# A change to a kernel

A Trainium2 kernel in raw Bass. Each change is traced through the code before it is run; then its result is given, and at the end why.

## The inputs

From the reference program:

~~~python
kernel_name = 'mk_audio_tower_d2_tok_audfeat256_r4_0c0dd4'
~~~

The reference program's inputs, by name, type and shape:

~~~text
x: float32 [64, 375, 16]
L0_tok_W: float32 [64, 256]
L0_tok_b: float32 [64]
L0_tok_gamma: float32 [64]
L0_tok_beta: float32 [64]
L0_attn_Wq: float32 [64, 64]
L0_attn_Wk: float32 [32, 64]
L0_attn_Wv: float32 [32, 64]
L0_attn_Wo: float32 [64, 64]
L0_ffn_gate_w: float32 [64, 8]
L0_ffn_gate_b: float32 [8]
L0_ffn_W1: float32 [8, 64, 128]
L0_ffn_b1: float32 [8, 128]
L0_ffn_W2: float32 [8, 128, 64]
L0_ffn_b2: float32 [8, 64]
L1_attn_x_mix: float32 [6, 64]
L1_attn_W_r: float32 [64, 64]
L1_attn_W_k: float32 [64, 64]
L1_attn_W_v: float32 [64, 64]
L1_attn_W_o: float32 [64, 64]
L1_attn_A_w: float32 [64, 64]
L1_attn_B_w: float32 [64, 64]
L1_attn_b_w: float32 [64]
L1_attn_A_a: float32 [64, 64]
L1_attn_B_a: float32 [64, 64]
L1_attn_b_a: float32 [64]
L1_attn_A_g: float32 [64, 128]
L1_attn_B_g: float32 [128, 64]
L1_attn_k_k: float32 [64]
L1_attn_k_a: float32 [64]
L1_attn_r_k: float32 [64]
L1_attn_gn_w: float32 [64]
L1_attn_gn_b: float32 [64]
L1_ffn_route_id: int32 [64]
L1_ffn_Wi: float32 [128, 64]
L1_ffn_bi: float32 [128]
L1_ffn_Wr: float32 [2, 16, 128, 128]
L1_ffn_br: float32 [2, 16, 128]
L1_ffn_Ws: float32 [2, 1, 128, 128]
L1_ffn_bs: float32 [2, 1, 128]
L1_ffn_Wo: float32 [64, 128]
L1_ffn_bo: float32 [64]
~~~

## The kernel

This version passes the check below. Parts that the changes do not touch are left out, as marked.

~~~python
import numpy as np
import concourse.bass as bass
from concourse import mybir
from contextlib import ExitStack
B, S_IN, F_IN = 64, 375, 16
PATCH, STRIDE, D = 16, 8, 64
T = (S_IN - PATCH) // STRIDE + 1
NH, NKV, HD = 8, 4, 8
E, HID = 8, 128
NR = 16
NL = 2
C = 4
PP = B // 2 // C
W = PP * T
LEVELS = (2, 4, 8, 16)
GT = 120
GROUPS_OF_TOKENS = W // GT
RT = 2 * GROUPS_OF_TOKENS
DECAY = -0.6065306597126334
SS_SCALE = 2.0 ** 20
NEG = -1.0e30
GROUPS = [
    [("tokA", 64), ("tokB", 64), ("mean", 128), ("cent", 128), ("vecs", 36)],
    [("wq", 128), ("wqr", 128), ("wk", 128), ("wkr", 128), ("wv", 2 * NKV * HD), ("cosq", T), ("sinq", T),
     ("cosk", T), ("sink", T), ("headmask", NH), ("identf", 128), ("wo", 128)],
    [("gw", 2 * E), ("gb", E), ("desc", E), ("b1", E), ("w1", E * HID), ("w2", E * D), ("b2", 128)],
    [("Wr", 128), ("Wk", 128), ("Wvf", 128), ("Aw", 128), ("Bw", 128), ("Aa", 128), ("Ba", 128),
     ("Ag", 128), ("Bg", 64), ("Wo", 128), ("reset", W), ("mask4", 4 * T), ("maskL", T), ("negm1", T),
     ("negm1T", T), ("eye2", 2 * T), ("levels", len(LEVELS) * 2 * T), ("row32", 1)],
    [("Wi", 128), ("Ws", NL * 128), ("WoT", 64), ("Rb", NL * 128)],
]
COL, GROUP_OF, N_CONST = {}, {}, 0
GROUP_RANGE = []
# ... lines 34 to 40 left out
VECS = ["tok_b", "gamma", "beta", "b_w", "b_a", "k_k", "k_a", "r_k", "gn_w", "gn_b", "bi", "bo",
        "eps_ln", "eps_gn", "zero", "ten_ln2", "mix0", "mix1", "mix2", "mix3", "mix4", "mix5", "eidx", "shared",
        "cw_mid", "cw_low", "rb_mid", "rb_low", "feat0", "feat1", "tok0", "tok1", "tok", "early0", "early1"]
H_, N_ = 0, W
def slot(i):
    return i * W
ATT_, Q_, KX_, PB_ = W, 5 * W, 6 * W, 14 * W
VD_ = PB_ + 1024
PT_ = VD_ + PP * 2 * NKV * 18
XT_ = PT_ + 1024
CH = T + 1
MIXED = ("wq", "wqr", "wk")
PH, HW = PP // 2, W // 2
CW_PARTS = ((0, 0, GT), (2, 0, GT), (1, 0, HW - GT), (1, HW - GT, GT))
HG = NH // 2
UNITS = PP // 2
HA = 4
M4_, L_, TT_, U_, Y_ = slot(11), slot(9), slot(3), slot(19), slot(3)
KR_ = slot(1)
X_, VT_, LT_, TB_, SA_ = ((slot(5), slot(7)), (slot(1), slot(17)), (slot(10), slot(15)),
                               (slot(5), slot(7)), (slot(5), slot(19)))
WG1_ = slot(19) + PP * D
ARENA = WG1_ + 2 * PP * 128
CW_ = slot(13) + 160
G_ = (slot(6), slot(17))
SEMS = """rb_steps r_steps g_steps cst0 cst1 cst2 cst3 cst4 cst_bf ids psum0 init oneka rb_split
r_id r_oh wsI wsum
tok_mm tok_y h0 ln_xc ln_sq ln_var ln_log ln_rs ln_out
q_mm q_mul q_sum k_mm k_mul k_sum kx_lo kx v_mm vd s_mm s_max s_sub s_exp pt_mm pt_ev pv_mm o_rec att
attT_mm attT wo_mm h1
gate_mm g_sub g_exp cw cwT_mm c_hi c_r c_mid cwT b2_mm b2_add
hid_mm gelu y_mm cwb_mm cwb y_mul acc
wmix delta xi xa xi_late rk_mm rk vw_mm vw aw_mm aw_aa aw_sg ab_mm ab g_hid g_sig gg_mm gg cs ep em kk0 kk_sq kk_mm kk_cl kk_ln kk_rs
kk bt0 bt tk kp kt kr1 krr krb bon0 bon_mm bon vt_mm vt vd_hi
m_mm m_ev lv1 tt1 ltb ttb lt32 sab x_mm x_ev t_mm t_ev u_mm u_ev y_mm2 y_ev z_mm z_ev w_mm sa o_mm o_ev
gn_a bonb gn_g ro_mm h3 f_mm f_relu r_mm r_relu fo_mm fo out_done""".split()
LNS = ["lt", "l1", "l2", "l3", "gn", "l4"]
SEMS += [f"x{c}" for c in range(C)] + [f"wg{l}_{c}" for l in range(NL) for c in range(C)]
LAG = 2
def schedule():
    order = []
    def stage(*steps):
        for name, i in steps:
            order.extend((name, i, c) for c in range(C))
    def norm(k):
        stage(("mean", k), ("var", k))
    stage(("tok", 0))
    norm(0)
# ... lines 89 to 107 left out
    order.append(("top2", 0, 0))
    stage(("hid", 0), ("hid", 1), ("cwT", 0), ("cw2", 0), ("b2", 0), ("cb", 0), ("y", 0))
    for i in range(1, E):
        stage(("cb", i))
# ... lines 112 to 130 left out
ORDER = schedule()
COUNT = {}
for _name, _i, _c in ORDER:
    COUNT[_name, _i, _c] = 1 + sum(1 for key in COUNT if key[0] == _name)
def audio_tower(nc, xT, consts, masks_bf, route, wr, out):
    fp32, bf16, i32 = mybir.dt.float32, mybir.dt.bfloat16, mybir.dt.int32
    ALU, ACT, AX = mybir.AluOpType, mybir.ActivationFunctionType, mybir.AxisListType
    ctx = ExitStack()
    with ctx:
        def sb(name, shape, dt):
            return ctx.enter_context(nc.sbuf_tensor(name, shape, dt))
        sem = {n: ctx.enter_context(nc.semaphore(n)) for n in SEMS}
        K = sb("K", [128, N_CONST], fp32)
        KB = sb("KB", [128, 128 + T + E * 128], bf16)
# ... lines 145 to 154 left out
        PS = ctx.enter_context(nc.psum_tensor("PS", [128, 2 * C, 512], fp32))
        def k(name, lo=0, hi=None, p0=0, p1=128):
            o, w = COL[name]
            return K[p0:p1, o + lo:o + (w if hi is None else hi)]
        def vec(name):
            o = COL["vecs"][0] + VECS.index(name)
            return K[:, o:o + 1]
        def a(c, off, n=W, p0=0, p1=128):
            return arena[p0:p1, c, off:off + n]
        def pair(ap, t=T):
            return ap.rearrange("q (p t) -> q p t", t=t)
        def bank(c, b, n=W, lo=0, p0=0, p1=128):
            return PS[p0:p1, 2 * c + b, lo:lo + n]
        def twin(c, lo=0):
            return PS[:, 2 * c:2 * c + 2, lo:lo + HW]
        def both(c, n=W):
            return PS[:, 2 * c:2 * c + 2, 0:n]
        def over_pairs(ap, n=PP):
            return ap.unsqueeze(1).broadcast_to([ap.shape[0], n, ap.shape[1]])
        def half(c, off, j, lo, n, rows=T):
            return arena[64 * j:64 * j + rows, c, off + lo:off + lo + n]
        def halves(ap):
            return ap.rearrange("q (b w) -> q b w", b=2)
        def to_bank(c, b, n, j, i, rows):
            return PS[64 * j:64 * j + rows, 2 * c + b, n * i:n * i + n]
        def kr(c):
            return a(c, KR_, 2 * W).rearrange("q (p u t) -> q p u t", u=2, t=T)
        def m2(c):
            return a(c, M4_, 4 * W).rearrange("q (p u t) -> q p u t", u=4, t=T)[:, :, 2, :]
        def values_of(c, hh):
            vd = a(c, VD_, PP * 2 * NKV * 18, 64 * hh, 64 * hh + 64).rearrange("q (x u) -> q x u", u=18)
            source = bank(c, 0, 512, 0, 64 * hh, 64 * hh + 64).rearrange("q (x d) -> q x d", d=HD)
            return vd[:, :, 9 * hh:9 * hh + HD], source
        def gate(r, n=C * RT * E):
            return a(0, slot(14) + C * RT * E * r, n)
        def part_bf(c, i):
            return a(c, slot(i), W // 2).bitcast(bf16)
        rtmp = a(0, ARENA - 4 * B, 4 * B, 0, 1).rearrange("q (r b) -> q r b", b=B)
        identb, maskb, selb = KB[:, 0:128], KB[:, 128:128 + T], KB[:, 128 + T:]
        LN_EXP = "natural_log_exp_and_others"
        NORM_SLOTS = {p: (slot(2), slot(3)) for p in LNS}
# ... lines 196 to 198 left out
        def _(sp):
            def load_consts(g):
                lo, hi = GROUP_RANGE[g]
                sp.dma_start(K[:, lo:hi], consts[:, lo:hi]).then_inc(sem[f"cst{g}"], 16)
            load_consts(0)
            for c in range(C):
                sp.dma_start(a(c, XT_, 2 * PP * CH), xT[:, c, :]).then_inc(sem[f"x{c}"], 16)
            sp.dma_start(rid[:], route[0:1, :]).then_inc(sem["ids"], 16)
            sp.dma_start(ridb[:], route[0:1, :].broadcast_to([3 * (NR + 1), B])).then_inc(sem["ids"], 16)
            load_consts(1)
            sp.dma_start(KB[:], masks_bf).then_inc(sem["cst_bf"], 16)
            for g in (4, 2, 3):
                load_consts(g)
            sp.wait_ge(sem["r_id"], 1)
            for l in range(NL):
                for c in range(C):
                    if l == 1:
                        sp.wait_ge(sem["h1"], c + 1)
                    for j in range(2):
                        for i in range(PP):
                            b = 32 * j + PP * c + i
                            e = sp.value_load(ride[0:1, b:b + 1], min_val=0, max_val=NR)
                            n = PP * j + i
                            dst = WG0[:, 2 * PP * c + n, :] if l == 0 else a(c, WG1_ + 128 * n, 128)
                            sp.dma_start(dst, wr[:, bass.ds(e * 128 + l * (NR + 1) * 128, 128)]).then_inc(
                                sem[f"wg{l}_{c}"], 16)
            for c in range(C):
                sp.wait_ge(sem["fo"], c + 1)
                sp.dma_start(out[:, c * W:(c + 1) * W], a(c, slot(6))).then_inc(sem["out_done"], 16)
            sp.wait_ge(sem["out_done"], 16 * C)
# ... lines 229 to 241 left out
            def shared_plus_identity():
                pool.wait_ge(sem["cst4"], 16)
                pool.wait_ge(sem["cst1"], 16)
                for l in range(NL):
                    ws = k("Ws", 128 * l, 128 * l + 128)
                    g.tensor_tensor(ws, ws, k("identf"), ALU.add).then_inc(sem["wsI"], 1)
            def add_shared(l, c):
                pool.wait_ge(sem["wsI"], l + 1)
                pool.wait_ge(sem[f"wg{l}_{c}"], 16 * 2 * PP)
                w = WG0[:, 2 * PP * c:2 * PP * (c + 1), :] if l == 0 else a(c, WG1_, 2 * PP * 128).rearrange(
                    "q (b n) -> q b n", n=128)
                shared = k("Ws", 128 * l, 128 * l + 128).unsqueeze(1).broadcast_to([128, 2 * PP, 128])
                g.tensor_tensor(w, w, shared, ALU.add).then_inc(sem["wsum"], 1)
# ... lines 255 to 304 left out
        def _(act):
            s = nc.scalar
            loaded = [None]
            def tables(name):
                if loaded[0] != name:
                    s.preload_act_table_set(name)
                    loaded[0] = name
            tables(LN_EXP)
            act.wait_ge(sem["cst0"], 16)
            for name, i, c in ORDER:
                n = COUNT[name, i, c]
                if name == "tok":
                    act.wait_ge(sem["tok_mm"], n)
                    s.activation(a(c, H_), bank(c, 0), ACT.Identity, bias=vec("tok_b")).then_inc(sem["tok_y"], 1)
                elif name == "mean":
                    sq = NORM_SLOTS[LNS[i]][1]
                    act.wait_ge(sem["ln_xc"], n)
                    if LNS[i] == "gn":
                        s.activation(a(c, sq), bank(c, 0), ACT.Square).then_inc(sem["ln_sq"], 1)
                    else:
                        s.activation(halves(a(c, sq)), twin(c), ACT.Square).then_inc(sem["ln_sq"], 1)
                elif name == "var":
                    sq = NORM_SLOTS[LNS[i]][1]
                    tables(LN_EXP)
                    act.wait_ge(sem["ln_var"], n)
                    if LNS[i] == "gn":
                        s.activation(a(c, sq), bank(c, 1), ACT.Ln, bias=vec("eps_gn")).then_inc(sem["ln_log"], 1)
                    else:
                        s.activation(halves(a(c, sq)), twin(c, HW), ACT.Ln, bias=vec("eps_ln")).then_inc(sem["ln_log"], 1)
                    act.wait_ge(sem["ln_log"], n)
                    s.activation(a(c, sq), a(c, sq), ACT.Exp, scale=-0.5).then_inc(sem["ln_rs"], 1)
                elif name == "kx":
                    act.wait_ge(sem["k_sum"], COUNT["k", 0, c])
# ... lines 338 to 363 left out
                elif name == "cwT":
                    act.wait_ge(sem["cwT_mm"], n)
                    s.copy(part_bf(c, 10), bank(c, 1)).then_inc(sem["c_hi"], 1)
                elif name == "cw2":
                    act.wait_ge(sem["c_r"], n)
                    s.copy(part_bf(c, 11), a(c, slot(5))).then_inc(sem["c_mid"], 1)
                elif name == "hid":
                    tables("gelu_and_others")
# ... lines 372 to 374 left out
                elif name == "cb":
                    act.wait_ge(sem["cwb_mm"], n)
                    s.copy(a(c, slot(8 + i % 2)), bank(c, 1)).then_inc(sem["cwb"], 1)
                elif name == "mixes":
# ... lines 379 to 386 left out
                elif name == "vw":
                    tables("sigmoid_and_others")
                    act.wait_ge(sem["vw_mm"], n)
                    s.copy(halves(a(c, slot(11))), twin(c))
                    s.activation(halves(a(c, slot(12))), twin(c, HW), ACT.Tanh).then_inc(sem["vw"], 1)
                    act.wait_ge(sem["kk0"], n)
                    s.activation(a(c, slot(4)), a(c, slot(3)), ACT.Square).then_inc(sem["kk_sq"], 1)
                elif name == "aw":
                    tables("sigmoid_and_others")
                    act.wait_ge(sem["aw_aa"], n)
                    s.activation(halves(a(c, slot(14))), twin(c, HW), ACT.Sigmoid, bias=vec("b_w")).then_inc(sem["aw_sg"], 1)
                elif name == "ab":
                    tables("sigmoid_and_others")
                    act.wait_ge(sem["ab_mm"], n)
                    s.activation(a(c, slot(15)), bank(c, 0), ACT.Sigmoid, bias=vec("b_a")).then_inc(sem["ab"], 1)
                elif name == "gh":
# ... lines 403 to 468 left out
        def _(dve):
# ... lines 470 to 503 left out
            def mixed_weights():
                dve.wait_ge(sem["cst3"], 16)
                dve.wait_ge(sem["q_mm"], C)
                dve.wait_ge(sem["k_mm"], C)
                for m, (name, u) in enumerate((("Wr", 0), ("Wk", 2), ("Aw", 1))):
                    v.tensor_scalar(k(MIXED[m]), k(name), vec(f"mix{u}"), None, ALU.mult).then_inc(sem["wmix"], 1)
            route_ids()
            small = RT * E
            for name, i, c in ORDER:
                n = COUNT[name, i, c]
                if name == "var":
                    out_, sq = NORM_SLOTS[LNS[i]]
                    dst = out_ if LNS[i] in ("lt", "gn") else N_
                    dve.wait_ge(sem["ln_rs"], n)
                    if LNS[i] == "gn":
                        v.tensor_tensor(a(c, dst), bank(c, 0), a(c, sq), ALU.mult).then_inc(sem["ln_out"], 1)
                    else:
                        v.tensor_tensor(halves(a(c, dst)), twin(c), halves(a(c, sq)), ALU.mult).then_inc(sem["ln_out"], 1)
                    if LNS[i] == "lt":
                        dve.wait_ge(sem["ln_out"], n)
# ... lines 524 to 538 left out
                elif name in ("q", "k"):
# ... lines 540 to 542 left out
                    dve.wait_ge(sem[f"{name}_mm"], n)
                    for to, lo, angle in ((d0, 0, f"cos{name}"), (d1, HW, f"sin{name}")):
                        last = v.tensor_tensor(
                            a(c, to).rearrange("q (b p t) -> q b p t", b=2, t=T),
                            twin(c, lo).rearrange("q b (p t) -> q b p t", t=T),
                            k(angle).unsqueeze(1).unsqueeze(1).broadcast_to([128, 2, PH, T]), ALU.mult)
                    last.then_inc(sem[f"{name}_mul"], 1)
# ... lines 550 to 583 left out
                    def step(instruction):
                        steps[0] += 1
                        instruction.then_inc(sem["g_steps"], 1)
                        dve.wait_ge(sem["g_steps"], steps[0])
                    def rows(r):
                        return gate(r).rearrange("q (r e) -> q r e", e=E)
                    def chunks(ap):
                        return ap.rearrange("q (c p e) -> q c p e", c=C, e=E)
                    def wide(ap):
                        return ap.unsqueeze(2).broadcast_to([128, C * RT, E])
# ... lines 594 to 617 left out
                        def thrice(r):
                            return gate(r)[:, cc * small:(cc + 1) * small].rearrange(
                                "q (p e) -> q p e", e=E).unsqueeze(2).broadcast_to([128, RT, 3, E])
                        v.tensor_tensor(a(cc, CW_, 3 * small).rearrange("q (p r e) -> q p r e", r=3, e=E), thrice(1),
                                        thrice(0), ALU.mult).then_inc(sem["cw"], 1)
                elif name == "cwT":
                    dve.wait_ge(sem["c_hi"], n)
                    v.scalar_tensor_tensor(out=a(c, slot(5)), in0=part_bf(c, 10), scalar=vec("cw_mid"), in1=bank(c, 1),
                                           op0=ALU.mult, op1=ALU.add).then_inc(sem["c_r"], 1)
                elif name == "cw2":
                    dve.wait_ge(sem["c_mid"], n)
                    v.scalar_tensor_tensor(out=part_bf(c, 12), in0=part_bf(c, 11), scalar=vec("cw_low"),
                                           in1=a(c, slot(5)), op0=ALU.mult, op1=ALU.add).then_inc(sem["cwT"], 1)
                elif name == "b2":
                    dve.wait_ge(sem["b2_mm"], n)
                    v.tensor_tensor(a(c, H_), a(c, H_), bank(c, 0), ALU.add).then_inc(sem["b2_add"], 1)
                elif name == "y":
# ... lines 635 to 646 left out
                elif name == "aw":
                    dve.wait_ge(sem["aw_mm"], n)
                    v.tensor_copy(halves(a(c, slot(13))), twin(c)).then_inc(sem["aw_aa"], 1)
                    dve.wait_ge(sem["aw_sg"], n)
# ... lines 651 to 664 left out
                elif name == "kk":
                    dve.wait_ge(sem["kk_mm"], n)
                    v.tensor_scalar(a(c, slot(4)), bank(c, 1), float(D), 1e-24, ALU.mult,
                                    ALU.max).then_inc(sem["kk_cl"], 1)
# ... lines 669 to 678 left out
                elif name == "bon":
                    dve.wait_ge(sem["bon_mm"], n)
                    v.scalar_tensor_tensor(out=a(c, slot(8)), in0=bank(c, 1), scalar=float(D), in1=a(c, slot(11)),
                                           op0=ALU.mult, op1=ALU.mult).then_inc(sem["bon"], 1)
                elif name == "m":
                    dve.wait_ge(sem["m_mm"], n)
                    src = PS[:, 2 * c:2 * c + 2, 0:10 * T].rearrange("q b (i u) -> q b i u", u=5 * T)
                    m4 = a(c, M4_ + i * 2 * W, 2 * W).rearrange("q (b i u) -> q b i u", b=2, u=4 * T)
                    lm = a(c, L_ + i * (W // 2), W // 2).rearrange("q (b i u) -> q b i u", b=2, u=T)
                    v.tensor_tensor(m4, src[:, :, :, 0:4 * T],
                                    k("mask4").unsqueeze(1).unsqueeze(1).broadcast_to([128, 2, 2, 4 * T]),
                                    ALU.mult)
                    v.tensor_tensor(lm, src[:, :, :, 4 * T:5 * T],
                                    k("maskL").unsqueeze(1).unsqueeze(1).broadcast_to([128, 2, 2, T]),
                                    ALU.mult).then_inc(sem["m_ev"], 1)
                elif name == "lx":
                    dve.wait_ge(sem["x_mm"], n)
                    x = a(c, X_[0], 2 * (X_[1] - X_[0])).rearrange("q (j w) -> q j w", j=2)[:, :, 0:W]
                    level = k("levels", 2 * i * T, 2 * (i + 1) * T).rearrange("q (j t) -> q j t", j=2)
                    v.tensor_tensor(x.rearrange("q j (p t) -> q j p t", t=T),
                                    pair(bank(c, 0)).unsqueeze(1).broadcast_to([128, 2, PP, T]),
                                    level.unsqueeze(2).broadcast_to([128, 2, PP, T]), ALU.mult).then_inc(sem["x_ev"], 1)
                elif name == "lt":
                    dve.wait_ge(sem["t_mm"], n)
                    if i < len(LEVELS) - 1:
                        tt = halves(a(c, TT_, 2 * W))
                        v.tensor_tensor(tt, tt, both(c), ALU.subtract).then_inc(sem["t_ev"], 1)
                    else:
                        tt = a(c, TT_, 2 * W).rearrange("q (p u t) -> q p u t", u=2, t=T)[:, :, 1, :]
                        v.tensor_tensor(tt, tt, pair(bank(c, 1)), ALU.subtract).then_inc(sem["t_ev"], 1)
                elif name == "w":
                    dve.wait_ge(sem["w_mm"], n)
                    v.tensor_tensor(a(c, Y_, 512), a(c, Y_, 512), bank(c, 1, 512), ALU.subtract).then_inc(sem["sa"], 1)
                    dve.wait_ge(sem["sa"], 2 * n - 1)
                    v.tensor_scalar(a(c, SA_[1], 512), a(c, Y_, 512), vec("tok1"), None, ALU.mult).then_inc(sem["sa"], 1)
                elif name == "ro":
                    dve.wait_ge(sem["ro_mm"], n)
                    v.tensor_tensor(a(c, H_), a(c, H_), bank(c, 0), ALU.add).then_inc(sem["h3"], 1)
                elif name == "fo":
                    dve.wait_ge(sem["fo_mm"], n)
                    v.scalar_tensor_tensor(out=a(c, slot(6)), in0=bank(c, 0), scalar=vec("bo"), in1=a(c, H_), op0=ALU.add,
                                           op1=ALU.add).then_inc(sem["fo"], 1)
        @block.tensor
        def _(pe):
            def mm(o, l, r, start=True, stop=True):
                return nc.tensor.matmul(o, l, r, start=start, stop=stop)
            def two_tiles(o, l, r, start=True, stop=True):
                for j in range(2):
                    last = mm(o[64 * j:64 * j + 64], l[:, 64 * j:64 * j + 64], r, start=start, stop=stop)
                return last
            def m4(c, p, u):
                return a(c, M4_ + (4 * p + u) * T, T)
            def tt(c, p, u):
                return a(c, TT_ + (2 * p + u) * T, T)
            def four_tiles(c, lo, l, src, start=True, stop=True):
                for row in range(2):
                    for col in range(2):
                        p0, p1 = 64 * row, 64 * row + 64
                        last = mm(bank(c, row, HW, lo, 64 * col, 64 * col + 64), l[p0:p1, p0:p1],
                                  a(c, src + HW * col, HW, p0, p1), start=start, stop=stop)
                return last
            def mixed(c, lo, l, m):
                four_tiles(c, lo, l, N_, stop=False)
                return four_tiles(c, lo, k(MIXED[m]), slot(2), start=False)
            def half_and_half(c, lo, l, src):
                for b in range(2):
                    last = two_tiles(bank(c, b, HW, lo), l, a(c, src + HW * b, HW))
                return last
            def turned(c, l, src0, src1):
                for b, src in ((0, src0), (1, src1)):
                    for j in range(2):
                        last = mm(bank(c, 0, HW, HW * b, 64 * j, 64 * j + 64), l, a(c, src + HW * j, HW))
                return last
            def at(p, j):
                return (j * PH + p % PH) * T
            pairs = [(i, j) for i in range(PP) for j in range(2)]
            quads = [(row, col) for row in range(2) for col in range(2)]
            pe.wait_ge(sem["psum0"], 1)
            pe.wait_ge(sem["cst0"], 16)
            for name, i, c in ORDER:
                n = COUNT[name, i, c]
                if name == "tok":
                    pe.wait_ge(sem[f"x{c}"], 16)
                    xt = a(c, XT_, 2 * PP * CH).rearrange("q (j p t) -> q j p t", j=2, t=CH)
                    for h in range(2):
                        to = bank(c, 0, W, 0, 64 * h, 64 * h + 64).rearrange("q (j p t) -> q j p t", j=2, t=T)
                        mm(to, k("tokA"), xt[:, :, PH * h:PH * h + PH, 0:T], stop=False)
                        last = mm(to, k("tokB"), xt[:, :, PH * h:PH * h + PH, 1:T + 1], start=False)
                    last.then_inc(sem["tok_mm"], 1)
                elif name == "mean":
                    ready = {"lt": ("tok_y", c + 1), "l1": ("h0", c + 1), "l2": ("h1", c + 1),
                             "l3": ("acc", COUNT["y", E - 1, c]), "gn": ("o_ev", c + 1), "l4": ("h3", c + 1)}[LNS[i]]
                    pe.wait_ge(sem[ready[0]], ready[1])
                    if LNS[i] == "gn":
                        two_tiles(bank(c, 0), k("cent"), a(c, slot(9))).then_inc(sem["ln_xc"], 1)
                    else:
                        four_tiles(c, 0, k("cent"), H_).then_inc(sem["ln_xc"], 1)
                elif name == "var":
                    pe.wait_ge(sem["ln_sq"], COUNT["mean", i, c])
                    sq = NORM_SLOTS[LNS[i]][1]
                    if LNS[i] == "gn":
                        two_tiles(bank(c, 1), k("mean"), a(c, sq)).then_inc(sem["ln_var"], 1)
                    else:
                        half_and_half(c, HW, k("mean"), sq).then_inc(sem["ln_var"], 1)
                elif name == "q":
                    if c == 0:
                        pe.wait_ge(sem["cst1"], 16)
                    pe.wait_ge(sem["ln_out"], COUNT["var", 1, c])
                    four_tiles(c, 0, k("wq"), N_)
                    four_tiles(c, HW, k("wqr"), N_).then_inc(sem["q_mm"], 1)
                elif name == "k":
                    pe.wait_ge(sem["q_mul"], n)
                    four_tiles(c, 0, k("wk"), N_)
                    four_tiles(c, HW, k("wkr"), N_).then_inc(sem["k_mm"], 1)
                elif name == "v":
                    pe.wait_ge(sem["k_mul"], n)
                    for p in range(PP):
                        for hh in range(2):
                            last = mm(PS[64 * hh:64 * hh + T, 2 * c, 64 * p:64 * p + 64], a(c, N_ + p * T, T), k("wv"))
                    last.then_inc(sem["v_mm"], 1)
                elif name == "s":
                    pe.wait_ge(sem["kx"], n)
                    if i == 0:
                        if c == 0:
                            pe.wait_ge(sem["cst_bf"], 16)
                        pe.wait_ge(sem["vd_hi"], c + 1)
                        pe.wait_ge(sem["q_sum"], COUNT["q", 0, c])
                        pe.wait_ge(sem["kx_lo"], COUNT["kx", 0, c])
                        pe.wait_ge(sem["vd"], c + 1)
                    else:
                        pe.wait_ge(sem["att"], COUNT["pv", i - 1, c])
                    for j, h in quads:
                        rows = 64 * j, 64 * j + 64
                        mm(PS[64 * h:64 * h + 64, 2 * c + j, 0:W].rearrange("q (h t) -> q h t", t=T),
                           identb[rows[0]:rows[1], rows[0]:rows[1]],
                           maskb[rows[0]:rows[1], :].unsqueeze(1).broadcast_to([64, NH, T]), stop=False)
                    for p in range(2):
                        for j, h in quads:
                            rows = 64 * j, 64 * j + 64
                            last = mm(PS[64 * h:64 * h + T, 2 * c + j, HG * T * p:HG * T * (p + 1)],
                                      a(c, Q_ + (2 * i + p) * T, T, *rows),
                                      a(c, KX_ + (2 * i + p) * W + HG * T * h, HG * T, *rows), start=False, stop=(p == 1))
# ... lines 821 to 827 left out
                elif name == "pv":
                    pe.wait_ge(sem["pt_ev"], COUNT["t", i, c])
                    for p in range(2):
                        pp = 2 * i + p
                        for g in range(NKV):
                            for j in range(2):
                                last = mm(bank(c, 1, 18, 64 * (NKV * p + g) + T, 64 * j, 64 * j + T),
                                          a(c, PT_ + 512 * j + 256 * p + 128 * (g % 2) + 64 * (g // 2), T, 0, 64 + T),
                                          a(c, VD_ + (((j * PH + pp % PH) * 2 + pp // PH) * NKV + g) * 18, 18, 0, 64 + T))
                    last.then_inc(sem["pv_mm"], 1)
                elif name == "attT":
                    pe.wait_ge(sem["att"], COUNT["pv", UNITS - 1, c])
                    for q in range(PH):
                        for j, h in quads:
                            p = PH * h + q
                            last = mm(bank(c, 0, T, at(p, j), 64 * h, 64 * h + 64), a(c, ATT_ + p * D, D),
                                      k("identf", 64 * j, 64 * j + T))
                    last.then_inc(sem["attT_mm"], 1)
                elif name == "wo":
                    pe.wait_ge(sem["attT"], n)
                    four_tiles(c, 0, k("wo"), slot(4)).then_inc(sem["wo_mm"], 1)
                elif name == "gate":
                    if c == 0:
                        pe.wait_ge(sem["cst2"], 16)
                    pe.wait_ge(sem["ln_out"], COUNT["var", 2, c])
                    for g in range(GROUPS_OF_TOKENS):
                        last = mm(bank(c, 0, 2 * E, 2 * E * g, 0, GT), a(c, N_ + GT * g, GT), k("gw"))
                    last.then_inc(sem["gate_mm"], 1)
                elif name == "cwT":
                    pe.wait_ge(sem["cw"], n)
                    pe.wait_ge(sem["gelu"], COUNT["hid", 1, c])
                    for g, lo, hi in CW_PARTS:
                        j, to = divmod(GT * g + lo, HW)
                        for h in range(2):
                            last = mm(bank(c, 1, hi - lo, HW * h + to, 64 * j, 64 * j + 3 * E),
                                      a(c, CW_ + 3 * E * (2 * g + h), 3 * E, 0, GT), k("identf", lo, hi, 0, GT))
                    last.then_inc(sem["cwT_mm"], 1)
                elif name == "b2":
                    pe.wait_ge(sem["c_r"], n)
                    two_tiles(bank(c, 0), k("b2"), a(c, slot(5))).then_inc(sem["b2_mm"], 1)
                elif name == "hid":
                    if i == 0:
                        pe.wait_ge(sem["g_steps"], 1)
                    elif i == 1:
                        pe.wait_ge(sem["gelu"], COUNT["hid", 0, c])
                    else:
                        pe.wait_ge(sem["y_mul"], COUNT["y", i - 2, c])
                        pe.wait_ge(sem["cwb"], COUNT["cb", i - 1, c])
                    for j in range(2):
                        last = mm(bank(c, j), k("w1", i * HID, i * HID + HID, 64 * j, 64 * j + 64), half(c, N_, j, 0, W, 64))
                    last.then_inc(sem["hid_mm"], 1)
                elif name == "cb":
                    if i == 0:
                        pe.wait_ge(sem["cwT"], n)
                    else:
                        pe.wait_ge(sem["cwb"], COUNT["cb", i - 1, c])
                    two_tiles(bank(c, 1), selb[:, i * 128:i * 128 + 128], part_bf(c, 12)).then_inc(sem["cwb_mm"], 1)
                elif name == "y":
                    if i == 0:
                        pe.wait_ge(sem["b2_add"], n)
                    pe.wait_ge(sem["gelu"], COUNT["hid", min(i + 1, E - 1), c])
                    if i == E - 1:
                        pe.wait_ge(sem["y_mul"], COUNT["y", i - 1, c])
                    turned(c, k("w2", i * D, i * D + D), G_[i % 2], G_[i % 2] + W).then_inc(sem["y_mm"], 1)
                elif name == "rk":
                    if c == 0:
                        pe.wait_ge(sem["cst3"], 16)
                        pe.wait_ge(sem["wmix"], 3)
                    pe.wait_ge(sem["delta"], n)
                    mixed(c, 0, k("Wr"), 0)
                    mixed(c, HW, k("Wk"), 1).then_inc(sem["rk_mm"], 1)
                elif name == "vw":
                    pe.wait_ge(sem["rk"], n)
                    pe.wait_ge(sem["xi"], n)
                    four_tiles(c, 0, k("Wvf"), slot(6))
                    mixed(c, HW, k("Aw"), 2).then_inc(sem["vw_mm"], 1)
                elif name == "aw":
                    pe.wait_ge(sem["xi_late"], n)
                    pe.wait_ge(sem["vw"], n)
                    four_tiles(c, 0, k("Aa"), slot(7))
                    half_and_half(c, HW, k("Bw"), slot(12)).then_inc(sem["aw_mm"], 1)
                elif name == "ab":
                    pe.wait_ge(sem["aw_sg"], n)
                    two_tiles(bank(c, 0), k("Ba"), a(c, slot(13))).then_inc(sem["ab_mm"], 1)
                elif name == "gh":
                    pe.wait_ge(sem["ab"], n)
                    pe.wait_ge(sem["aw_sg"], n)
                    for j in range(2):
                        last = mm(bank(c, j), k("Ag", 0, 128, 64 * j, 64 * j + 64), half(c, slot(8), j, 0, W, 64))
                    last.then_inc(sem["g_hid"], 1)
                elif name == "gg":
                    pe.wait_ge(sem["g_sig"], n)
                    turned(c, k("Bg"), slot(16), slot(17)).then_inc(sem["gg_mm"], 1)
                elif name == "kk":
                    pe.wait_ge(sem["kk_sq"], n)
                    two_tiles(bank(c, 1), k("mean"), a(c, slot(4))).then_inc(sem["kk_mm"], 1)
                elif name == "bon":
                    pe.wait_ge(sem["bon0"], n)
                    pe.wait_ge(sem["kk_cl"], n)
                    two_tiles(bank(c, 1), k("mean"), a(c, slot(8))).then_inc(sem["bon_mm"], 1)
                elif name == "m":
                    if i == 0:
                        for ready in ("bt", "kt", "krb", "kr1", "bon"):
                            pe.wait_ge(sem[ready], COUNT["kk", 0, c])
                    else:
                        pe.wait_ge(sem["m_ev"], COUNT["m", 0, c])
                    for q in range(PP // 2):
                        p = i * PP // 2 + q
                        for u in range(3):
                            for j in range(2):
                                kt, bt, kr1 = [half(c, at + p * T, j, 0, T, 64) for at in (slot(7), slot(5), KR_ + p * T)]
                                kr2 = half(c, KR_ + 2 * p * T, j, 0, 2 * T, 64)
                                l, r = [(kt, kr2), (bt, kr2), (kr1, bt)][u]
                                col = (q % 2) * 5 * T + 2 * T * u
                                last = mm(PS[64 * j:64 * j + T, 2 * c + q // 2, col:col + (1 if u == 2 else 2) * T], l, r)
                    last.then_inc(sem["m_mm"], 1)
                elif name == "vt":
                    pe.wait_ge(sem["m_ev"], COUNT["m", 1, c])
                    for p, j in pairs:
                        last = mm(to_bank(c, 0, D, j, p, T), a(c, slot(6) + at(p, j), T),
                                  k("Wvf", 64 * (p // PH), 64 * (p // PH) + 64))
                    last.then_inc(sem["vt_mm"], 1)
                elif name == "lx":
                    if i == 0:
                        pe.wait_ge(sem["tt1"], COUNT["m", 1, c])
                        pe.wait_ge(sem["ltb"], COUNT["m", 1, c])
                        pe.wait_ge(sem["vt"], COUNT["vt", 0, c])
                    else:
                        pe.wait_ge(sem["t_ev"], COUNT["lt", i - 1, c])
                    for p, j in pairs:
                        last = mm(to_bank(c, 0, T, j, p, T), a(c, LT_[j] + p * T, T), tt(c, p, 0))
                    last.then_inc(sem["x_mm"], 1)
                elif name == "lt":
                    pe.wait_ge(sem["x_ev"], n)
                    for p in range(PP):
                        if i < len(LEVELS) - 1:
                            lo = (p % 4) * 2 * T
                            for j in range(2):
                                last = mm(PS[64 * j:64 * j + T, 2 * c + p // 4, lo:lo + T], tt(c, p, 1),
                                          a(c, X_[j] + p * T, T))
                            for j in range(2):
                                last = mm(PS[64 * j:64 * j + T, 2 * c + p // 4, lo + T:lo + 2 * T],
                                          a(c, X_[j] + p * T, T), tt(c, p, 1))
                        else:
                            for j in range(2):
                                last = mm(to_bank(c, 1, T, j, p, T), a(c, X_[j] + p * T, T), tt(c, p, 1))
                    last.then_inc(sem["t_mm"], 1)
                elif name == "u":
                    pe.wait_ge(sem["t_ev"], COUNT["lt", len(LEVELS) - 1, c])
                    for p, j in pairs:
                        last = mm(to_bank(c, 0, D, j, p, T), m4(c, p, 0), a(c, VT_[j] + p * D, D))
                    last.then_inc(sem["u_mm"], 1)
                elif name == "y2":
                    pe.wait_ge(sem["ttb"], n)
                    pe.wait_ge(sem["u_ev"], n)
                    for p, j in pairs:
                        last = mm(to_bank(c, 1, D, j, p, T), a(c, TB_[j] + p * T, T), a(c, U_ + p * D, D))
                    last.then_inc(sem["y_mm2"], 1)
                elif name == "z":
                    pe.wait_ge(sem["lt32"], n)
                    pe.wait_ge(sem["y_ev"], n)
                    for p, j in pairs:
                        last = mm(to_bank(c, 0, D, j, p, T), a(c, LT_[j] + p * T, T), a(c, Y_ + p * D, D))
                    last.then_inc(sem["z_mm"], 1)
                elif name == "w":
                    pe.wait_ge(sem["z_ev"], n)
                    for p, j in pairs:
                        last = mm(to_bank(c, 1, D, j, p, T), a(c, TB_[j] + p * T, T), a(c, U_ + p * D, D))
                    last.then_inc(sem["w_mm"], 1)
                elif name == "o":
                    pe.wait_ge(sem["sab"], n)
                    pe.wait_ge(sem["sa"], 2 * n)
                    for p in range(PP):
                        for u in range(2):
                            for j in range(2):
                                last = mm(bank(c, 0, T, p * T, 64 * j, 64 * j + 64),
                                          a(c, (SA_, VT_)[u][j] + p * D, D), m4(c, p, (3, 1)[u]), start=(u == 0),
                                          stop=(u == 1))
                    last.then_inc(sem["o_mm"], 1)
                elif name == "ro":
                    pe.wait_ge(sem["gn_g"], n)
                    two_tiles(bank(c, 0), k("Wo"), a(c, slot(10))).then_inc(sem["ro_mm"], 1)
                elif name == "f":
                    if c == 0:
                        pe.wait_ge(sem["cst4"], 16)
                        pe.wait_ge(sem["r_oh"], 1)
                        pe.wait_ge(sem["rb_split"], 1)
                    pe.wait_ge(sem["ln_out"], COUNT["var", 5, c])
                    for j in range(2):
                        last = mm(bank(c, j), k("Wi", 0, 128, 64 * j, 64 * j + 64), half(c, N_, j, 0, W, 64))
                    last.then_inc(sem["f_mm"], 1)
                elif name == "r":
                    if i == 0:
                        pe.wait_ge(sem["f_relu"], c + 1)
                    else:
                        pe.wait_ge(sem["r_relu"], COUNT["r", 0, c])
                    pe.wait_ge(sem["wsum"], n)
                    src = slot(2 if i == 0 else 4)
                    for h in range(2):
                        mm(bank(c, h).rearrange("q (j p t) -> q j p t", j=2, t=T), rb_split[:, 1, 128 * i:128 * i + 128],
                           oneh.rearrange("q (j c p) -> q j c p", j=2, c=C)[:, :, c, PH * h:PH * h + PH].unsqueeze(3).broadcast_to(
                               [3 * (NR + 1), 2, PH, T]), stop=False)
                    for h in range(2):
                        for j in range(2):
                            for q in range(PH):
                                p = PH * h + q
                                b = PP * j + p
                                for lo in range(0, 128, 64):
                                    w = WG0[:, 2 * PP * c + b, lo:lo + 64] if i == 0 else a(c, WG1_ + 128 * b + lo, 64)
                                    last = mm(bank(c, h, T, at(p, j), lo, lo + 64), w, a(c, src + h * W + at(p, j), T),
                                              start=False, stop=(j == 1 and q == PH - 1))
                    last.then_inc(sem["r_mm"], 1)
                elif name == "fo":
                    pe.wait_ge(sem["r_relu"], COUNT["r", 1, c])
                    turned(c, k("WoT"), slot(2), slot(3)).then_inc(sem["fo_mm"], 1)
def shape_constants():
# ... lines 1044 to 1048 left out
    cos = np.tile(np.cos(emb).T, (2 * NH, 1)).astype(np.float32)
    sin = np.tile(np.sin(emb).T, (2 * NH, 1)).astype(np.float32)
    sign = np.tile(np.where(np.arange(HD) < HD // 2, -1.0, 1.0), 2 * NH)[:, None].astype(np.float32)
# ... lines 1052 to 1057 left out
    t = np.arange(T)[None, :]
    z["mean"] = ((q[:, None] // 64) == (q[None, :] // 64)) / float(D)
    z["cent"] = np.eye(128) - z["mean"]
    z["desc"] = np.tile(float(E) - np.arange(E)[None, :], (128, 1))
    z["reset"] = np.tile((np.arange(W) % T != 0)[None, :], (128, 1))
# ... lines 1063 to 1078 left out
def kernel(**inputs):
# ... lines 1080 to 1085 left out
    def bd(m):
        o = np.zeros((128, 2 * m.shape[1]), np.float32)
        o[:64, :m.shape[1]] = m
        o[64:, m.shape[1]:] = m
        return o
    def dup(m):
        return np.concatenate([m, m], 0)
# ... lines 1093 to 1096 left out
    cst.update(
        tokA=wt[:, :128].T, tokB=wt[:, 128:].T, wq=bd(wq.T), wqr=bd(wq[rot].T), wk=bd(wk.T), wkr=bd(wk[rot].T),
        wv=bd(inp["L0_attn_Wv"].T), wo=bd(inp["L0_attn_Wo"].T), gw=bd(inp["L0_ffn_gate_w"]),
        gb=np.tile(inp["L0_ffn_gate_b"][None], (128, 1)), b1=inp["L0_ffn_b1"].T,
        w1=dup(inp["L0_ffn_W1"].transpose(1, 0, 2).reshape(D, -1)),
        w2=inp["L0_ffn_W2"].transpose(1, 0, 2).reshape(HID, -1),
        Wr=bd(inp["L1_attn_W_r"]), Wk=bd(inp["L1_attn_W_k"]), Wvf=bd(inp["L1_attn_W_v"]),
        Aw=bd(inp["L1_attn_A_w"]), Bw=bd(inp["L1_attn_B_w"]), Aa=bd(inp["L1_attn_A_a"]), Ba=bd(inp["L1_attn_B_a"]),
        Ag=dup(inp["L1_attn_A_g"]), Bg=inp["L1_attn_B_g"], Wo=bd(inp["L1_attn_W_o"]),
        Wi=dup(inp["L1_ffn_Wi"].T), Ws=inp["L1_ffn_Ws"][:, 0].transpose(2, 0, 1).reshape(128, -1),
        WoT=inp["L1_ffn_Wo"].T)
    b2 = np.zeros((128, 128), np.float32)
    b2[0:E, 0:64] = inp["L0_ffn_b2"]
    b2[64:64 + E, 64:128] = inp["L0_ffn_b2"]
    rb = np.zeros((128, NL * 128), np.float32)
    for part in range(3):
        at = part * (NR + 1)
        rb[at:at + NR] = inp["L1_ffn_br"].transpose(1, 0, 2).reshape(NR, -1)
        rb[at + NR] = inp["L1_ffn_bs"][:, 0].reshape(-1)
    cst["b2"], cst["Rb"] = b2, rb
    vecs = np.zeros((128, 36), np.float32)
    cols = dict(tok_b=inp["L0_tok_b"], gamma=inp["L0_tok_gamma"], beta=inp["L0_tok_beta"], b_w=inp["L1_attn_b_w"],
# ... lines 1119 to 1128 left out
    row = np.arange(128)
# ... lines 1130 to 1152 left out
    args = [nc.dram_tensor(n, v.shape, _mybir.dt.from_np(v.dtype), kind="ExternalInput").ap() for n, v in arrays.items()]
    args.append(nc.dram_tensor("out", (128, C * W), _mybir.dt.float32, kind="ExternalOutput").ap())
# ... lines 1155 to 1159 left out
~~~

## The check

Each version is built for the chip and then run in the instruction-level simulator with its race detector on. The run must end, and the outputs must be finite and agree with the reference within bounds. A version can fail by a data race, a semaphore race, a deadlock, NaN or inf, wrong values, a read of memory that it has not written, or a refusal by the build. The simulator fills memory that was never written with NaN and refuses most reads of bytes that still belong to an earlier tile.

## Change 1, to the kernel above

~~~diff
--- before.py
+++ after.py
@@ -722,9 +722,9 @@
         def _(pe):
             def mm(o, l, r, start=True, stop=True):
                 return nc.tensor.matmul(o, l, r, start=start, stop=stop)
-            def two_tiles(o, l, r, start=True, stop=True):
-                for j in range(2):
-                    last = mm(o[64 * j:64 * j + 64], l[:, 64 * j:64 * j + 64], r, start=start, stop=stop)
+            def on_diagonal(o, l, r, start=True, stop=True):
+                for lo in range(0, 128, 64):
+                    last = mm(o[lo:lo + 64], l[lo:lo + 64, lo:lo + 64], r[lo:lo + 64], start=start, stop=stop)
                 return last
             def m4(c, p, u):
                 return a(c, M4_ + (4 * p + u) * T, T)
@@ -742,7 +742,7 @@
                 return four_tiles(c, lo, k(MIXED[m]), slot(2), start=False)
             def half_and_half(c, lo, l, src):
                 for b in range(2):
-                    last = two_tiles(bank(c, b, HW, lo), l, a(c, src + HW * b, HW))
+                    last = on_diagonal(bank(c, b, HW, lo), l, a(c, src + HW * b, HW))
                 return last
             def turned(c, l, src0, src1):
                 for b, src in ((0, src0), (1, src1)):
@@ -770,14 +770,14 @@
                              "l3": ("acc", COUNT["y", E - 1, c]), "gn": ("o_ev", c + 1), "l4": ("h3", c + 1)}[LNS[i]]
                     pe.wait_ge(sem[ready[0]], ready[1])
                     if LNS[i] == "gn":
-                        two_tiles(bank(c, 0), k("cent"), a(c, slot(9))).then_inc(sem["ln_xc"], 1)
+                        on_diagonal(bank(c, 0), k("cent"), a(c, slot(9))).then_inc(sem["ln_xc"], 1)
                     else:
                         four_tiles(c, 0, k("cent"), H_).then_inc(sem["ln_xc"], 1)
                 elif name == "var":
                     pe.wait_ge(sem["ln_sq"], COUNT["mean", i, c])
                     sq = NORM_SLOTS[LNS[i]][1]
                     if LNS[i] == "gn":
-                        two_tiles(bank(c, 1), k("mean"), a(c, sq)).then_inc(sem["ln_var"], 1)
+                        on_diagonal(bank(c, 1), k("mean"), a(c, sq)).then_inc(sem["ln_var"], 1)
                     else:
                         half_and_half(c, HW, k("mean"), sq).then_inc(sem["ln_var"], 1)
                 elif name == "q":
@@ -864,7 +864,7 @@
                     last.then_inc(sem["cwT_mm"], 1)
                 elif name == "b2":
                     pe.wait_ge(sem["c_r"], n)
-                    two_tiles(bank(c, 0), k("b2"), a(c, slot(5))).then_inc(sem["b2_mm"], 1)
+                    on_diagonal(bank(c, 0), k("b2"), a(c, slot(5))).then_inc(sem["b2_mm"], 1)
                 elif name == "hid":
                     if i == 0:
                         pe.wait_ge(sem["g_steps"], 1)
@@ -881,7 +881,7 @@
                         pe.wait_ge(sem["cwT"], n)
                     else:
                         pe.wait_ge(sem["cwb"], COUNT["cb", i - 1, c])
-                    two_tiles(bank(c, 1), selb[:, i * 128:i * 128 + 128], part_bf(c, 12)).then_inc(sem["cwb_mm"], 1)
+                    on_diagonal(bank(c, 1), selb[:, i * 128:i * 128 + 128], part_bf(c, 12)).then_inc(sem["cwb_mm"], 1)
                 elif name == "y":
                     if i == 0:
                         pe.wait_ge(sem["b2_add"], n)
@@ -905,10 +905,14 @@
                     pe.wait_ge(sem["xi_late"], n)
                     pe.wait_ge(sem["vw"], n)
                     four_tiles(c, 0, k("Aa"), slot(7))
-                    half_and_half(c, HW, k("Bw"), slot(12)).then_inc(sem["aw_mm"], 1)
+                    for b in range(2):
+                        for j in range(2):
+                            last = mm(bank(c, b, HW, HW, 64 * j, 64 * j + 64), k("Bw", 64 * j, 64 * j + 64),
+                                      a(c, slot(12) + HW * b, HW))
+                    last.then_inc(sem["aw_mm"], 1)
                 elif name == "ab":
                     pe.wait_ge(sem["aw_sg"], n)
-                    two_tiles(bank(c, 0), k("Ba"), a(c, slot(13))).then_inc(sem["ab_mm"], 1)
+                    on_diagonal(bank(c, 0), k("Ba"), a(c, slot(13))).then_inc(sem["ab_mm"], 1)
                 elif name == "gh":
                     pe.wait_ge(sem["ab"], n)
                     pe.wait_ge(sem["aw_sg"], n)
@@ -920,11 +924,11 @@
                     turned(c, k("Bg"), slot(16), slot(17)).then_inc(sem["gg_mm"], 1)
                 elif name == "kk":
                     pe.wait_ge(sem["kk_sq"], n)
-                    two_tiles(bank(c, 1), k("mean"), a(c, slot(4))).then_inc(sem["kk_mm"], 1)
+                    on_diagonal(bank(c, 1), k("mean"), a(c, slot(4))).then_inc(sem["kk_mm"], 1)
                 elif name == "bon":
                     pe.wait_ge(sem["bon0"], n)
                     pe.wait_ge(sem["kk_cl"], n)
-                    two_tiles(bank(c, 1), k("mean"), a(c, slot(8))).then_inc(sem["bon_mm"], 1)
+                    on_diagonal(bank(c, 1), k("mean"), a(c, slot(8))).then_inc(sem["bon_mm"], 1)
                 elif name == "m":
                     if i == 0:
                         for ready in ("bt", "kt", "krb", "kr1", "bon"):
@@ -1006,7 +1010,7 @@
                     last.then_inc(sem["o_mm"], 1)
                 elif name == "ro":
                     pe.wait_ge(sem["gn_g"], n)
-                    two_tiles(bank(c, 0), k("Wo"), a(c, slot(10))).then_inc(sem["ro_mm"], 1)
+                    on_diagonal(bank(c, 0), k("Wo"), a(c, slot(10))).then_inc(sem["ro_mm"], 1)
                 elif name == "f":
                     if c == 0:
                         pe.wait_ge(sem["cst4"], 16)
~~~

### Trace

1. The diff, hunk by hunk.
- Hunk 1: `two_tiles` becomes `on_diagonal`. Operands change from `l[:, 64j:64j+64]` and whole `r` to `l[lo:lo+64, lo:lo+64]` and `r[lo:lo+64]`; the output `o[lo:lo+64]` is as before.
- Hunk 2: `half_and_half` calls it: `bank(c, b, HW, lo)`, step "var" for the five norms other than "gn", `ln_var`.
- Hunk 3: "gn" mean (`cent`, slot 9, bank 0, `ln_xc`) and var (`mean`, bank 1, `ln_var`).
- Hunk 4: "b2": `k("b2")`, slot 5, bank 0, `b2_mm`.
- Hunk 5: "cb": `selb`, `part_bf(c, 12)`, bank 1, `cwb_mm`.
- Hunk 6: "aw" writes out the old full-height form for `Bw`; "ab" uses `on_diagonal` with `Ba`, slot 13, bank 0, `ab_mm`.
- Hunk 7: "kk" (slot 4) and "bon" (slot 8), `mean`, bank 1.
- Hunk 8: "ro": `Wo`, slot 10, bank 0, `ro_mm`.

2. Numbers. T = (375 − 16)//8 + 1 = 45, PP = 8, W = 360, HW = 180. `bank(c, b)` is physical bank 2c + b: chunk 0 has banks 0 and 1, chunk 2 has 4 and 5, chunk 3 has 6 and 7. A row of 360 fp32 fits the 512 of a bank.

3. What does `on_diagonal` issue? Trip lo = 0: stationary rows 0..63, columns 0..63, moving partitions 0..63, output partitions 0..63. Trip lo = 64: stationary and moving on partitions 64..127, output partitions 64..127 of the same bank. The Trainium skill, "TensorE: Matmul & The Clock Gate", states that the row of the tile position follows the start partition of the two operands and the column follows the start partition of the output. The positions are therefore (0, 0) and (64, 64), both allowed values, with matching operand starts. The old positions were (0, 0) and (0, 64) at 128 rows: one row tile, two column tiles. The new pair is legal in shape but lies in two different row tiles.

4. Are the values the same? The dropped terms are the off-diagonal 64×64 blocks of `l`.
- `mean` is `(q[:, None] // 64) == (q[None, :] // 64)` over D: zero off the diagonal blocks; `cent` is `np.eye(128) - z["mean"]`, likewise.
- `b2` is filled only at `[0:E, 0:64]` and `[64:64 + E, 64:128]`.
- `Wo=bd(...)` of a 64×64 matrix is block diagonal at 64.
- `Ba=bd(inp["L1_attn_B_a"])`: `bd` fills `o[:64, :w]` and `o[64:, w:]`, and `("Ba", 128)` gives w = 64, so the blocks split at 64.
- The lines that build `selb` are left out; its block form is not established here.
For every printed matrix the sums lose only products with zero.

5. Does any read move to unwritten bytes? Each new operand is a partition slice of the old one, so the two trips together read half of `l` and all of `r`. No new name is read. No new read of unwritten memory arises.

6. Written-bits. Both trips carry `start=True`; the first clears bits on quadrants 0–1 of the bank, the second on quadrants 2–3. In "var" the clear covers the whole bank, including columns 0..179 written by `four_tiles(c, 0, k("cent"), H_)`; only bits are cleared, that group is complete, and its readers are ScalarE and VectorE. Accumulation is undisturbed.

7. Semaphores. Each call still returns `last` with one `then_inc`, so `ln_var` counts n = 1..4 for "lt", 5..8 for "l1", up to 24. The TensorE page states that matmuls start and end in program order, so the increment on the second trip covers the first. No wait was removed or added. Counts agree with the consumers, e.g. `act.wait_ge(sem["ln_var"], n)`.

8. Do two row tiles write one bank with nothing between them? The Trainium skill, "PSUM — Partial Sum Buffer", quotes the vendor's rule: different column tiles may use one bank at once on disjoint partitions, different row tiles may not use the same bank at once, and software must synchronise them. In `on_diagonal` the body is two `mm` calls back to back, no `then_inc` on the first and no `pe.wait_ge` before the second. Program order does not separate them: the TensorE page shows matmuls in distinct row groups running concurrently, starts about 4 ns apart. First site in `ORDER`: `stage(("tok", 0))`, then `norm(0)`, i.e. ("mean", 0, c) and ("var", 0, 0). There `half_and_half(0, HW, k("mean"), slot(3))` issues:
- b = 0: row tile 0 into bank 0, partitions 0..63, columns 180..359; row tile 64 into bank 0, partitions 64..127, same columns.
- b = 1: the same pair into bank 1.
Chunk 3 repeats this on banks 6 and 7. Each pair is two row tiles in one bank, 180 columns long, overlapping in time.

9. Does the disjoint partition range close it? The measured collision on the PSUM page is for row tiles writing one bank and one quadrant, and here the quadrants differ (0–1 against 2–3). The quoted rule, however, grants the disjoint-partition allowance to column tiles only and forbids row tiles per bank. The layout elsewhere follows that reading: `four_tiles` writes `bank(c, row, ...)`, "hid", "gh" and "f" write `bank(c, j)` for row half j, and "s" writes bank `2 * c + j`; `half_and_half` then reads its full-height operand. `on_diagonal` is the one printed form that sends both row halves to a single bank. No line closes the suspicion; the doubt left is whether the check counts per bank or per bank and quadrant.

10. Remaining sites. "gn", "b2", "ab", "ro" (bank 0) and "cb", "kk", "bon", "gn" var (bank 1) repeat the same pair at 360 columns; "cb" does so 8 times per chunk in bf16.

11. The written-out `Bw` loop. `bank(c, b, HW, HW, 64j, 64j+64)`, `k("Bw", 64j, 64j+64)` on all 128 partitions and `a(c, slot(12) + HW*b, HW)` reproduce the old four matmuls: (b, j) = (0,0), (0,1), (1,0), (1,1), one `aw_mm` increment on the last. These are column tiles at full height, which the rule allows in one bank.

12. Weighing. Shapes, values on the printed matrices, reads, bits and semaphore counts hold. The fault of step 8 is in the instruction stream on every schedule and is met at the first variance matmul, bank 0 of chunk 0, long before "cb", where an unseen `selb` could at most give wrong values later. A refusal at build for the same pair is possible but rests on no printed line. The version is expected to fail with a PSUM bank conflict between two unsynchronised row-tile matmuls, reported as a data race.

Verdict before the run: it fails with a data race (chance of passing: 27 in 100).

### Result

The version passed the check.

## Why change 1 passed

A near version failed with a data race:

~~~text
PsumBankConflict: PSUM bank conflict (core 0): PE WRITE(PS) and the earlier PE WRITE(PS) both use PSUM bank 0, partitions 64-95, and nothing orders them: the earlier instruction is PE instruction #1350 and engine PE is only synchronized with PE instructions through #1324. PSUM collision: two Tensor Engine matmuls from different row tiles (stationary operands at SBUF partitions 0 and 64, tiling mode 64x64) write the same PSUM bank quadrant (partitions 64-127 and 64-127) without ordering. The PE array runs different row tiles of one tiling mode concurrently; on trn2 this is NRT error 1004 (PSUM_COLLISION) at 4 or more fp32 columns per matmul and silently wrong sums at 1-2 columns.
[cut]
~~~

From that version to this one:

~~~diff
--- before.py
+++ after.py
@@ -906,5 +906,9 @@
                     pe.wait_ge(sem["vw"], n)
                     four_tiles(c, 0, k("Aa"), slot(7))
-                    half_and_half(c, HW, k("Bw"), slot(12)).then_inc(sem["aw_mm"], 1)
+                    for b in range(2):
+                        for j in range(2):
+                            last = mm(bank(c, b, HW, HW, 64 * j, 64 * j + 64), k("Bw", 64 * j, 64 * j + 64),
+                                      a(c, slot(12) + HW * b, HW))
+                    last.then_inc(sem["aw_mm"], 1)
                 elif name == "ab":
                     pe.wait_ge(sem["aw_sg"], n)
~~~

The unit of collision is bank × 32-partition quadrant. The message states it (two row tiles "write the same PSUM bank quadrant"), and it matches the measured case in the Trainium skill, "PSUM — Partial Sum Buffer". The vendor sentence quoted there is stricter, per bank; the check follows the quadrant. Each `on_diagonal` pair writes `o[0:64]` from row tile 0 and `o[64:128]` from row tile 64: no shared quadrant.

The exposed place is "aw". `four_tiles(c, 0, k("Aa"), slot(7))` writes `bank(c, row, HW, lo, 64 * col, 64 * col + 64)`, so row tile 0 writes partitions 64-127 of bank 2c (row 0, col 1). The near version followed it, with no `pe.wait_ge` between, by `half_and_half(c, HW, k("Bw"), slot(12))`, whose second matmul is row tile 64 into bank 2c, partitions 64-127. Only this site differs between the two versions, so that is the message's pair: bank 0, stationary partitions 0 and 64, mode 64x64, outputs 64-127 twice.

The written-out loop keeps `k("Bw", 64 * j, 64 * j + 64)` on all 128 partitions, a full-height operand outside the 64x64 mode, as `two_tiles` did in the kernel before. Elsewhere a wait precedes `on_diagonal`; in "var", `pe.wait_ge(sem["ln_sq"], COUNT["mean", i, c])` follows, through `ln_xc`, the completion of `four_tiles`. Same-bank, different-quadrant row tiles on a chip: not run.

The trace in hindsight. Step 9 went wrong. It noted "here the quadrants differ (0–1 against 2–3)", then followed the vendor sentence and the layout to a count per bank, though it had named the measured per-quadrant case. The skill page's definition of a collision and its measured row-tile case are both per bank × quadrant; only the quoted vendor sentence is per bank. Step 12 inherits the error: the pairs that steps 8 and 10 list are in the code, but they are no fault under this check.

Step 11 closed the `Bw` loop without asking why that one site stayed full height. Its neighbour `four_tiles(c, 0, k("Aa"), slot(7))`, with no wait after it, shows the real risk. Step 6 set `on_diagonal` beside the preceding `four_tiles` writes for the written-bits only; no step compared their row tiles and quadrants.

Step 9's "the one printed form that sends both row halves to a single bank" is false: in "m", `half(c, ..., j, 0, T, 64)` operands write `PS[64 * j:64 * j + T, 2 * c + q // 2, ...]`, both j in one bank, in the passing kernel.

To carry over. When full-height matmuls become 64x64 row tiles, list row tile, bank and output quadrants for each new matmul and for the TensorE writes back to the last wait that covers them; the check fails where two row tiles of one tiling mode share bank and quadrant unordered.
